# A change to a kernel

A Trainium2 kernel in Tile for eight cores. Each change is traced through the code before it is run; then its result is given, and at the end why.

## The inputs

From the reference program:

~~~python
kernel_name = 'mk_decoder_preln_d1_seqx_r4_b41b0b'
~~~

The reference program's inputs, by name, type and shape, before any split over the cores:

~~~text
x: bfloat16 [2, 512, 512]
ctx_2048: bfloat16 [2, 1024, 512]
L0_attn_Wq: bfloat16 [512, 512]
L0_attn_Wk: bfloat16 [512, 512]
L0_attn_Wv: bfloat16 [512, 512]
L0_attn_Wo: bfloat16 [512, 512]
L0_attn_gamma: bfloat16 [32]
L0_attn_beta: bfloat16 [32]
L0_xattn_Wq: bfloat16 [512, 512]
L0_xattn_bq: bfloat16 [512]
L0_xattn_Wkv: bfloat16 [512, 1024]
L0_xattn_bkv: bfloat16 [1024]
L0_xattn_Wp: bfloat16 [512, 512]
L0_xattn_bp: bfloat16 [512]
L0_ffn_gate_w: bfloat16 [8, 512]
L0_ffn_w1: bfloat16 [8, 352, 512]
L0_ffn_w2: bfloat16 [8, 352, 512]
L0_ffn_w3: bfloat16 [8, 512, 352]
L0_ffn_sw1: bfloat16 [704, 512]
L0_ffn_sw2: bfloat16 [704, 512]
L0_ffn_sw3: bfloat16 [512, 704]
~~~

## The kernel

This version passes the check below. Parts that the changes do not touch are left out, as marked.

~~~python
import math
import numpy as np
import ml_dtypes
import concourse.bass as bass
from concourse import mybir
F32 = mybir.dt.float32
# ... lines 7 to 12 stand in the diff
AX = mybir.AxisListType
ET = mybir.EngineType
GROUPS = [list(range(8))]
CORES = ("core_a", "core_b", "hbm")
LN255 = math.log(255.0)
QS = 1.0 / math.sqrt(32.0)
def input_shard_spec():
    return {
        "x": ("core_a", ("core_b", "hbm"), None),
        "ctx_2048": ("core_a", ("core_b", "hbm"), None),
        "L0_attn_Wq": (CORES, None),
        "L0_attn_Wk": (CORES, None),
        "L0_attn_Wv": (CORES, None),
        "L0_ffn_w1": (CORES, None, None),
        "L0_ffn_w2": (CORES, None, None),
        "L0_ffn_w3": (CORES, None, None),
    }
def _const_tables():
    p = np.arange(128)
    ident = np.eye(128)
    same = (p[:, None] // 32) == (p[None, :] // 32)
    cent = np.eye(128) - same / 32.0
    tri = (p[:, None] <= p[None, :]).astype(np.float64)
# ... lines 36 to 46 stand in the diff
    ctab, stab = _const_tables()
    cdram = nc.inline_tensor(ctab, name="ctab")
    sdram = nc.inline_tensor(stab, name="stab")
    def vcopy(out, in_):
        V.tensor_copy(out, in_)
    def scopy(out, in_):
        S.copy(out, in_)
    def exchange(cc, sem, out, in_, **pattern):
        inc = cc.remote_dma_broadcast_einops(out, in_, remote_sem=cc.sems[sem], **pattern)
        cc.wait_inc(cc.sems[sem], inc, acquire=[out])
    GATHER = dict(repeat="R p f -> S p R f")
    SWAP = dict(rearrange="R P S F -> S P R F")
    with (
        tc.sbuf_pool(name="w", bufs=1) as W,
        tc.sbuf_pool(name="wk", bufs=2) as K,
    ):
        lpool = tc.sbuf_pool(name="L", bufs=1)
        L = lpool.__enter__()
        xpool = tc.psum_pool(name="px", bufs=1)
        PX = xpool.__enter__()
        ppool = tc.psum_pool(name="p1", bufs=1)
        PS = ppool.__enter__()
        def pss(shape=(128, 2, 512), dt=F32):
            return PS.tile(list(shape), dt, name="s", tag="s", bufs=2)
        def psb(shape=(128, 512), dt=F32):
            return PS.tile(list(shape), dt, name="b", tag="b", bufs=3)
        def pst8():
            return psb((128, 8, 128), BF)
        def pso(shape=(128, 512)):
            return PX.tile(list(shape), F32, name="o", tag="o", bufs=1)
        def rstd(mv, n, name):
            rs = K.tile([128, n], F32, name=name, bufs=1)
            V.tensor_scalar(rs[:], mv, 1e-5, None, ALU.add)
            G.tensor_tensor(rs[:], rs[:], mhalf[:, 0:n], ALU.pow)
            return rs
        def ln_row(src, name):
            st = K.tile([128, 6], F32, name=name + "st", bufs=1)
            mv = K.tile([128, 2], F32, name=name + "mv", bufs=1)
            V.bn_stats(st[:], src)
            V.bn_aggr(mv[:], st[:])
            return mv, rstd(mv[:, 1:2], 1, name + "rs")
        def transpose4(src, name, copy, get):
            ps = get()
            for i in range(4):
                P.transpose(ps[:, i, :], src[:, i * 128 : (i + 1) * 128], ident)
            o = W.tile([128, 4, 128], BF, name=name)
            copy(o[:], ps[:, 0:4, :])
            return o
        xnA = L.tile([128, 8, 512], BF, name="xnA")
        vamall = W.tile([128, 8, 4], F32, name="vamall")
        KT = W.tile([128, 8, 4, 256], BF, name="KT", tag="KT")
        VA = W.tile([128, 8, 2, 512], BF, name="VA", tag="VA")
        oA = W.tile([128, 8, 64], BF, name="oA")
        man = tc.manual_schedule(engines={ET.PE, ET.DVE, ET.Activation, ET.Pool, ET.SP})
        man.__enter__()
        col = tc.collective(
            replica_groups=GROUPS,
            shared_outs=[xnA[:], vamall[:], KT[:], VA[:], oA[:]],
            sems=5,
        )
        cc = col.__enter__()
        gb = W.tile([32, 2], BF, name="gb")
        S.dma_start(out=gb[:, 0:1], in_=ins["L0_attn_gamma"][:].unsqueeze(1))
        S.dma_start(out=gb[:, 1:2], in_=ins["L0_attn_beta"][:].unsqueeze(1))
        xown = W.tile([128, 512], BF, name="xown")
        D.dma_start(out=xown[:], in_=ins["x"][0])
        cons = W.tile([128, 516], BF, name="cons")
        S.dma_start(out=cons[:], in_=cdram[:, :])
        ident, cent, rep, bo = cons[:, 0:128], cons[:, 128:256], cons[:, 256:384], cons[:, 384:388]
        tri = cons[:, 388:516]
        w64 = L.tile([64, 3, 512], BF, name="w64")
        for i, n in enumerate(("L0_attn_Wq", "L0_attn_Wk", "L0_attn_Wv")):
            D.dma_start(out=w64[:, i, :], in_=ins[n][:, :])
        brow = W.tile([1, 2048], BF, name="brow")
        S.dma_start(out=brow[:, 0:1024], in_=ins["L0_xattn_bkv"][:].unsqueeze(0))
        cx = L.tile([128, 2, 512], BF, name="cx")
        D.dma_start(out=cx[:], in_=ins["ctx_2048"][0].rearrange("(a p) c -> p a c", p=128))
        wkv = L.tile([128, 4, 1024], BF, name="wkv")
# ... lines 125 to 135 stand in the diff
        ones = W.tile([1, 256], BF, name="ones")
        G.memset(ones[:], 1.0)
        wact = K.tile([1, 1], F32, name="wact", bufs=1)
        S.activation(wact[:], mhalf[0:1, 0:1], AF.Exp)
        wz = W.tile([128, 512], BF, name="wz")
        V.memset(wz[:], 0.0)
        def keep_warm(n, get):
            pw = get()
            for _ in range(n):
                P.matmul(pw[:], wz[:, 0:128], wz[:], start=True, stop=True)
        keep_warm(8, psb)
        mv, rs = ln_row(xown[:], "l1")
        pb = psb()
        P.matmul(pb[:, 0:2], rep[0:32, :], gb[:], start=True, stop=True)
        gcol = W.tile([128, 2], F32, name="gcol")
        bcol = W.tile([128, 1], BF, name="bcol")
        scopy(gcol[:], pb[:, 0:2])
        scopy(bcol[:], pb[:, 1:2])
        xn = L.tile([128, 512], BF, name="xn")
        V.tensor_scalar(xn[:], xown[:], mv[:, 0:1], rs[:], ALU.subtract, ALU.mult)
        ps = psb((128, 4, 128), BF)
        for i in range(4):
            P.transpose(ps[:, i, :], xn[:, i * 128 : (i + 1) * 128], ident)
        xnS = L.tile([128, 512], BF, name="xnS")
        vcopy(xnS[:], ps[:].rearrange("p a b -> p (a b)"))
# ... lines 161 to 168 stand in the diff
            t = pool.tile([128, 4, n], BF, name=name)
            eng.dma_start(out=t[:], in_=ins[name][:, :].rearrange("(a p) c -> p a c", p=128))
# ... lines 171 to 198 stand in the diff
        for i in range(8):
            P.transpose(ps[:, i, :], cx[:, i % 2, (i // 2) * 128 : (i // 2 + 1) * 128], ident)
        scopy(cxT[:].rearrange("p a (t b) -> p (a t) b", t=2), ps[:])
        wT = L.tile([128, 3, 4, 64], BF, name="wT")
        ps = pss()
        psv = ps[:].rearrange("p a (m c o) -> p (a m) c o", m=2, c=4)
        for m in range(3):
            for c in range(4):
                P.matmul(psv[:, m, c, :], w64[:, m, c * 128 : (c + 1) * 128], (cent if m < 2 else ident)[0:64, 0:64], start=True, stop=True)
        scopy(wT[:], psv[:, 0:3, :, :])
        pb = psb()
        P.matmul(pb[:, 0:1], cent, bcol[:], start=True, stop=True)
        betac = W.tile([128, 1], F32, name="betac")
        scopy(betac[:], pb[:, 0:1])
        kq = L.tile([128, 2, 512], BF, name="kq")
        kqi = L.tile([128, 2, 512], I16, name="kqi")
        am = K.tile([128, 2, 16], F32, name="am", bufs=1)
        iv = K.tile([128, 2, 16], F32, name="iv", bufs=1)
        pks = []
        for c in range(2):
            pk = psb()
            pks.append(pk[:].rearrange("p (h d) -> p h d", d=32))
            P.matmul(pk[:], ones[:, 0:128], brow[:, 0:512], start=True, stop=False)
            for a in range(4):
                P.matmul(pk[:], cxT[:, a, c * 128 : (c + 1) * 128], wkv[:, a, 0:512], start=False, stop=a == 3)
            V.tensor_reduce(am[:, c, :], pks[c], AX.X, ALU.max, apply_absolute_value=True)
        V.tensor_scalar(am[:], am[:], 1.0 / 127.0, 1e-8, ALU.mult, ALU.max)
        V.reciprocal(iv[:], am[:])
        for c in range(2):
            V.tensor_tensor(kqi[:, c, :].rearrange("p (h d) -> p h d", d=32), pks[c], iv[:, c, :].unsqueeze(2).to_broadcast([128, 16, 32]), ALU.mult)
        G.tensor_tensor(
            kq[:].rearrange("p c (h d) -> p (c h) d", d=32),
            kqi[:].rearrange("p c (h d) -> p (c h) d", d=32),
            am[:].rearrange("p a b -> p (a b)").unsqueeze(2).to_broadcast([128, 32, 32]),
            ALU.mult,
        )
        ps = pss()
        for m in range(2):
            for c in range(4):
                for b in range(2):
                    P.matmul(ps[64 * b : 64 * b + 64, m, :], wT[:, m, c, :], xnA[:, 4 * b : 4 * b + 4, c * 128 : (c + 1) * 128], start=c == 0, stop=c == 3)
        qkT = L.tile([128, 2, 512], BF, name="qkT")
        sq = L.tile([128, 2, 512], BF, name="sq")
        S.activation(qkT[:, 0, :], ps[:, 0, :], AF.Identity, bias=betac[:], scale=1.0)
        V.tensor_scalar(qkT[:, 1, :], ps[:, 1, :], betac[:], None, ALU.add)
        pvv = pso()
        for blk in range(8):
            for c in range(4):
                P.matmul(pvv[:, blk * 64 : blk * 64 + 64], xnA[:, blk, c * 128 : (c + 1) * 128], wT[:, 2, c, :], start=c == 0, stop=c == 3)
        aT = [L.tile([128, 4, n], BF, name=f"aT{t}") for t, n in enumerate((512, 384, 384))]
        aTs = [aT[0][:], aT[1][:], aT[2][:, :, 0:256], aT[2][:, :, 256:384]]
        psc = {}
        def scores(k):
            psc[k] = (pss(), pss())
            for t, c in (((0, 0),), ((1, 0),), ((2, 0), (3, 256)))[k]:
                n = 512 - 128 * t
                for bh in (0, 2, 1, 3):
                    r = slice(32 * bh, 32 * bh + 32)
                    P.matmul(psc[k][bh // 2][:, bh % 2, c : c + n], qkT[r, 1, t * 128 : (t + 1) * 128], qkT[r, 0, t * 128 : 512], start=True, stop=True)
        def square(k, i):
            n = 512 if k == 0 else 384
            S.activation(aT[k][:, 2 * i : 2 * i + 2, :], psc[k][i][:, :, 0:n], AF.Square)
        def causal(t):
            m = aTs[t][:, :, 0:128]
            V.tensor_tensor(m, m, tri.unsqueeze(1).to_broadcast([128, 4, 128]), ALU.mult)
# ... lines 264 to 272 left out
        for m in range(2):
            V.tensor_tensor(sq[:, m, :], qkT[:, m, :], qkT[:, m, :], ALU.mult)
        pv = psb()
        for m in range(2):
            for t in range(4):
                P.matmul(pv[:, 16 * m + 4 * t : 16 * m + 4 * t + 4], sq[:, m, t * 128 : (t + 1) * 128], bo, start=True, stop=True)
        ve = L.tile([128, 2, 4, 4], F32, name="ve")
        V.tensor_scalar(ve[:].rearrange("p a b c -> p (a b c)"), pv[:, 0:32], 1e-5, None, ALU.add)
        rkv = L.tile([128, 4, 4], F32, name="rkv")
        V.reciprocal(rkv[:], ve[:, 1, :, :])
        den0 = L.tile([128, 2, 4, 2], F32, name="den0")
        for b in range(2):
            V.tensor_scalar(den0[:, b], ve[:, 0, :, 2 * b : 2 * b + 2], 32e-5, None, ALU.mult)
        vx = L.tile([128, 4, 4, 33], BF, name="vx")
        for b in range(2):
            V.tensor_tensor(
                vx[:, :, 2 * b : 2 * b + 2, 0:32],
                pvv[:, 256 * b : 256 * b + 256].rearrange("p (t h d) -> p t h d", t=4, h=2),
                rkv[:, :, 2 * b : 2 * b + 2].unsqueeze(3).to_broadcast([128, 4, 2, 32]),
                ALU.mult,
            )
        vcopy(vx[:, :, :, 32:33], rkv[:].unsqueeze(3))
        vam = W.tile([128, 4], F32, name="vam")
        vT = L.tile([128, 4, 256], F32, name="vT")
        pvTs = []
        def values(half):
            pvT = psb((128, 2, 256))
            pvTs.append(pvT)
            for a in range(2):
                j = 2 * half + a
                P.matmul(pvT[:, a, :], brow[:, 512 + j * 128 : 640 + j * 128], ones[:], start=True, stop=False)
                for c in range(4):
                    P.matmul(pvT[:, a, :], wkv[:, c, 512 + j * 128 : 640 + j * 128], cxT[:, c, :], start=False, stop=c == 3)
            V.tensor_reduce(vam[:, 2 * half : 2 * half + 2], pvT[:], AX.X, ALU.max, apply_absolute_value=True)
        values(0)
        scores(1)
        square(1, 0)
        square(1, 1)
        causal(0)
        values(1)
        exchange(cc, 1, vamall[:], vam[:], **GATHER)
        scores(2)
        square(2, 0)
        square(2, 1)
        for half in range(2):
            S.copy(vT[:, 2 * half : 2 * half + 2, :], pvTs[half][:])
        causal(1)
        causal(2)
        causal(3)
        pav = pss()
        for tq in range(4):
            weighted(tq)
        o1 = L.tile([128, 2, 4, 2, 32], BF, name="o1")
        pov = pav[:, :, 0:264].rearrange("p a (x d) -> p a x d", d=33)
        den = K.tile([128, 2, 8], F32, name="den", bufs=1)
        V.tensor_tensor(den[:], pov[:, :, :, 32], den0[:].rearrange("p a t h -> p a (t h)"), ALU.add)
        V.reciprocal(den[:], den[:])
        V.tensor_tensor(o1[:].rearrange("p b t h d -> p b (t h) d"), pov[:, :, :, 0:32], den[:].unsqueeze(3).to_broadcast([128, 2, 8, 32]), ALU.mult)
        exchange(cc, 4, oA[:], o1[:].rearrange("p b t h d -> p (b t) (h d)"), **SWAP)
        ksl = W.tile([128, 4, 256], BF, name="ksl")
        ps = pst8()
        for i in range(8):
            P.transpose(ps[:, i, :], kq[:, i % 2, (i // 2) * 128 : (i // 2 + 1) * 128], ident)
        scopy(ksl[:].rearrange("p a (t b) -> p (a t) b", t=2), ps[:])
        exchange(cc, 2, KT[:].rearrange("p r a b -> p r (a b)"), ksl[:].rearrange("p a b -> p (a b)"), **GATHER)
        vs = K.tile([128, 4], F32, name="vs", bufs=1)
        vi = K.tile([128, 4], F32, name="vi", bufs=1)
        V.tensor_reduce(vs[:], vamall[:].rearrange("p r j -> p j r"), AX.X, ALU.max)
        V.tensor_scalar(vs[:], vs[:], 1.0 / 127.0, 1e-8, ALU.mult, ALU.max)
        V.reciprocal(vi[:], vs[:])
        vqi = L.tile([128, 4, 256], I16, name="vqi")
        vq = L.tile([128, 4, 256], BF, name="vq")
        for j in range(4):
# ... lines 346 to 379 stand in the diff
        ps = pst8()
        for i in range(8):
            P.transpose(ps[:, i, :], vq[:, i % 4, bass.ds(i // 4, 128, step=2)], ident)
        scopy(vsl[:].rearrange("p c (j b) -> p (c j) b", j=4), ps[:])
        exchange(cc, 3, VA[:].rearrange("p r a b -> p r (a b)"), vsl[:].rearrange("p a b -> p (a b)"), **GATHER)
        col.__exit__(None, None, None)
        py = pso()
        P.matmul(py[:], ident, xown[:], start=True, stop=False)
        for j in range(4):
            P.matmul(py[:], o1T[:, j, :], woT[:, j, :], start=False, stop=j == 3)
        mv, rs = ln_row(py[:], "l2")
        x1 = W.tile([128, 512], F32, name="x1")
        ffn_w12(1, (scopy, scopy))
        scopy(x1[:], py[:])
        xn2 = W.tile([128, 512], BF, name="xn2")
        V.tensor_scalar(xn2[:], py[:], mv[:, 0:1], rs[:], ALU.subtract, ALU.mult)
        xn2T = transpose4(xn2[:], "xn2T", vcopy, pst8)
        pq = pso()
        P.matmul(pq[:], ones[:, 0:128], brow[:, 1024:1536], start=True, stop=False)
        for a in range(4):
            P.matmul(pq[:], xn2T[:, a, :], wq2[:, a, :], start=False, stop=a == 3)
        ffn_w3((scopy, scopy))
        pqv = pq[:].rearrange("p (h d) -> p h d", d=32)
        qam = K.tile([128, 16], F32, name="qam", bufs=1)
        qiv = K.tile([128, 16], F32, name="qiv", bufs=1)
        qqi = W.tile([128, 16, 32], I16, name="qqi")
        qn = W.tile([128, 16, 32], BF, name="qn")
        qzv = qz[:].rearrange("p (j g) q -> p j g q", g=4)
        V.tensor_reduce(qam[:], pqv, AX.X, ALU.max, apply_absolute_value=True)
        V.tensor_scalar(qam[:], qam[:], QS / 127.0, 1e-8, ALU.mult, ALU.max)
        V.reciprocal(qiv[:], qam[:])
        V.tensor_scalar(qiv[:], qiv[:], -QS, None, ALU.mult)
        def quantise(a, b, eng):
            V.tensor_tensor(qqi[:, a:b, :], pqv[:, a:b, :], qiv[:, a:b].unsqueeze(2).to_broadcast([128, b - a, 32]), ALU.mult)
            eng.tensor_tensor(qn[:, a:b, :], qqi[:, a:b, :], qam[:, a:b].unsqueeze(2).to_broadcast([128, b - a, 32]), ALU.mult)
        def spread(a, b, get):
            ps = get()
            for i in range(a // 4, b // 4):
                P.transpose(ps[:, i - a // 4, :], qn[:, 4 * i : 4 * i + 4, :].rearrange("p h d -> p (h d)"), ident)
            for g in range(4):
                r = slice(32 * g, 32 * g + 32)
                (vcopy if g < 2 else scopy)(qzv[r, a // 4 : b // 4, g, :], ps[r, 0 : (b - a) // 4, :])
        quantise(0, 4, V)
        spread(0, 4, pst8)
        quantise(4, 16, G)
        gT = W.tile([128, 4, 8], BF, name="gT")
        ps = pst8()
        for a in range(4):
            P.transpose(ps[:, a, 0:8], gwn[:, a * 128 : (a + 1) * 128], ident[0:8, 0:8])
        vcopy(gT[:], ps[:, 0:4, 0:8])
        ppool.__exit__(None, None, None)
# ... lines 431 to 444 stand in the diff
        PIECES = ((4, 2), (6, 2), (0, 4))
        SLOTS, FIRST = {2: 2, 4: 2}, 1
        sp, mn, es, rTs, pts, raws = {}, {}, {}, {}, {}, {}
        def st_S(h, x):
            if h > 15:
                return
            r0, n = PIECES[x]
            ps = PS.tile([128, n, 256], F32, name=f"S{n}", tag=f"S{n}", bufs=SLOTS[n])
            for u in range(n // 2):
                P.matmul(ps[:, 2 * u : 2 * u + 2, :], qz[:, h, :], KT[:, r0 + 2 * u : r0 + 2 * u + 2, h // 4, :], start=True, stop=True)
            sp[h, x] = ps
        def st_red(h, x):
            if h > 15:
                return
            prev = mn.get(h)
            mn[h] = K.tile([128, 1], F32, name="mn", bufs=8)
            junk = K.tile([128, PIECES[x][1] * 256], BF, name="junk", bufs=1)
            V.tensor_scalar(
                junk[:], sp[h, x][:].rearrange("p a b -> p (a b)"), LN255, 3.0e38 if prev is None else prev[:], ALU.add, ALU.min, accum_out=mn[h][:]
            )
        def st_exp(h, x):
            if h not in es:
                es[h] = K.tile([128, 8, 256], U8, name="e", bufs=3)
            r0, n = PIECES[x]
            S.activation(es[h][:, r0 : r0 + n, :].rearrange("p a b -> p (a b)"), sp[h, x][:].rearrange("p a b -> p (a b)"), AF.Exp, bias=mn[h][:], scale=-1.0, accum_out=acc[:, h, x : x + 1])
        def st_T(h, half):
            if h < 0:
                return
            pt = PS.tile([128, 4, 128], BF, name="t", tag="t", bufs=1)
            for i in range(4):
                P.transpose(pt[:, i, :], es[h][:, 4 * half + i, :].bitcast(BF), ident)
            pts[h, half] = pt
        def st_ev(h, half, copy):
            if h < 0:
                return
            raw = K.tile([128, 4, 128], U16, name="raw", bufs=3)
            copy(raw[:], pts[h, half][:].bitcast(U16))
            raws[h, half] = raw
        def st_un(h, half):
            if h < 0:
                return
            rT = K.tile([128, 4, 2, 128], BF, name="rT", bufs=3)
            G.tensor_copy(rT[:], raws[h, half][:].bitcast(U8).rearrange("p r (q b) -> p r b q", b=2))
            rTs[h, half] = rT
        def st_PV(h, half):
            if h < 0:
                return
            for i in range(8):
                P.matmul(po[:, h * 32 : h * 32 + 32], rTs[h, half][:, i // 2, i % 2, :], VA[:, 4 * half + i // 2, i % 2, h * 32 : h * 32 + 32], start=half == FIRST and i == 0, stop=half != FIRST and i == 7)
        for x in (2, 0, 1):
            st_S(0, x)
            st_red(0, x)
        st_S(1, 2)
        po = pso()
        for h in range(16):
            st_exp(h, 0)
            st_T(h - 1, 0)
            st_red(h + 1, 2)
            st_S(h + 1, 0)
            st_ev(h - 1, 0, vcopy)
            st_un(h - 1, 0)
            st_exp(h, 1)
            st_red(h + 1, 0)
            st_PV(h - 1, 1)
            st_S(h + 1, 1)
            st_T(h, 1)
            st_exp(h, 2)
            st_red(h + 1, 1)
            st_ev(h, 1, scopy)
            if h == 0:
                spread(4, 16, lambda: PS.tile([128, 4, 128], BF, name="t", tag="t", bufs=1))
            st_un(h, 1)
            st_S(h + 2, 2)
            st_PV(h - 1, 0)
        st_T(15, 0)
        st_ev(15, 0, vcopy)
        st_un(15, 0)
        st_PV(15, 1)
        st_PV(15, 0)
        rsum = K.tile([128, 16], F32, name="rsum", bufs=1)
        V.tensor_reduce(rsum[:], acc[:], AX.X, ALU.add)
        V.reciprocal(rsum[:], rsum[:])
        o2 = W.tile([128, 512], BF, name="o2")
        V.tensor_tensor(
            o2[:].rearrange("p (h d) -> p h d", d=32),
            po[:].rearrange("p (h d) -> p h d", d=32),
            rsum[:].unsqueeze(2).to_broadcast([128, 16, 32]),
            ALU.mult,
        )
        ppool.__exit__(None, None, None)
        xpool.__exit__(None, None, None)
        man.__exit__(None, None, None)
# ... lines 537 to 543 stand in the diff
            return PS.tile(list(shape), F32, name="o", tag="o", bufs=1)
        o2T = transpose4(o2[:], "o2T", vcopy, pst)
        py = pso()
        P.matmul(py[:], ones[:, 0:128], brow[:, 1536:2048], start=True, stop=False)
        for j in range(4):
            P.matmul(py[:], o2T[:, j, :], wp2[:, j, :], start=False, stop=j == 3)
        x2 = W.tile([128, 512], F32, name="x2")
        V.tensor_tensor(x2[:], py[:], x1[:], ALU.add)
        mv, rs = ln_row(x2[:], "l3")
        x3f = W.tile([128, 512], F32, name="x3f")
        xhl = W.tile([128, 2, 512], BF, name="xhl")
        V.tensor_scalar(xhl[:, 0, :], x2[:], mv[:, 0:1], rs[:], ALU.subtract, ALU.mult)
# ... lines 556 to 631 stand in the diff
~~~

## The check

Each version is built for the chip and then run in the instruction-level simulator with its race detector on. The run must end, and the outputs must be finite and agree with the reference within bounds. A version can fail by a data race, a semaphore race, a deadlock, NaN or inf, wrong values, a read of memory that it has not written, or a refusal by the build. The simulator fills memory that was never written with NaN and refuses most reads of bytes that still belong to an earlier tile. Tile gives a tile its slot at its first write; tiles of one tag take their slots in the order in which the code first writes them, while other ready work may be reordered; a deadlock over slots is found when the kernel is built.

## Change 1, to the kernel above

~~~diff
--- before.py
+++ after.py
@@ -7,6 +7,7 @@
 BF = mybir.dt.bfloat16
 U16 = mybir.dt.uint16
 U8 = mybir.dt.uint8
+I32 = mybir.dt.int32
 I16 = mybir.dt.int16
 AF = mybir.ActivationFunctionType
 ALU = mybir.AluOpType
@@ -36,11 +37,9 @@
     bo = ((p[:, None] // 32) == np.arange(4)[None, :]) / 32.0
     rep = np.zeros((128, 128))
     rep[:32] = np.arange(32)[:, None] == (p[None, :] % 32)
-    sel = np.zeros((8, 8, 128))
-    for e in range(8):
-        sel[e, e, :] = 1.0
+    slot = np.broadcast_to(np.arange(1, 129)[None, :], (128, 128))
     c = np.concatenate([ident, cent, rep, bo, tri], axis=1)
-    return c.astype(ml_dtypes.bfloat16), sel.reshape(8, 1024).astype(ml_dtypes.bfloat16)
+    return c.astype(ml_dtypes.bfloat16), slot.astype(ml_dtypes.bfloat16)
 def kernel(tc, ins, outs):
     nc = tc.nc
     V, S, P, G, D = nc.vector, nc.scalar, nc.tensor, nc.gpsimd, nc.sync
@@ -125,11 +124,12 @@
         wkvd = ins["L0_xattn_Wkv"][:, :].rearrange("(a p) c -> p a c", p=128)
         D.dma_start(out=wkv[:, :, 0:512], in_=wkvd[:, :, 0:512])
         pid = D.partition_id()
-        r32 = pid * 32
-        rx = (pid // 2) * 112 + 256
-        ch = (pid % 2) * 256
+        sh = (pid // 4) * 352
+        sc = (pid % 4) * 128
         mhalf = W.tile([128, 8], F32, name="mhalf")
         G.memset(mhalf[:], -0.5)
+        eul = W.tile([128, 8], F32, name="eul")
+        G.memset(eul[:], math.e)
         warm = W.tile([128, 1], F32, name="warm")
         G.tensor_tensor(warm[:], mhalf[:, 0:1], mhalf[:, 0:1], ALU.mult)
         G.tensor_tensor(warm[:], warm[:], mhalf[:, 0:1], ALU.pow)
@@ -161,8 +161,8 @@
         exchange(cc, 0, xnA[:], xnS[:], **GATHER)
         qz = W.tile([128, 16, 128], BF, name="qz")
         G.memset(qz[:], 0.0)
-        fsl = W.tile([128, 5312], BF, name="fsl")
-        G.memset(fsl[96:128, 5056:5312], 0.0)
+        fsl = W.tile([128, 5440], BF, name="fsl")
+        G.memset(fsl[96:128, 4800:5440], 0.0)
         gate = K.tile([1, 8], BF, name="gate", bufs=1)
         D.dma_start(out=gate[:], in_=xnS[0:1, 0:8])
         def load_w(name, n, eng, pool):
@@ -171,28 +171,24 @@
             return t
         D.dma_start(out=wkv[:, :, 512:1024], in_=wkvd[:, :, 512:1024])
         wo1n = load_w("L0_attn_Wo", 512, D, L)
-        wq2 = load_w("L0_xattn_Wq", 512, D, W)
+        wq2 = load_w("L0_xattn_Wq", 512, D, L)
         D.dma_start(out=brow[:, 1024:1536], in_=ins["L0_xattn_bq"][:].unsqueeze(0))
-        f1n = L.tile([128, 3, 512], BF, name="f1n")
-        f2n = L.tile([128, 3, 512], BF, name="f2n")
-        f3n = L.tile([128, 4, 384], BF, name="f3n")
-        f1x = L.tile([112, 256], BF, name="f1x")
-        f2x = L.tile([112, 256], BF, name="f2x")
-        f3x = L.tile([128, 2, 112], BF, name="f3x")
-        for t, tx, a, b in ((f1n, f1x, "L0_ffn_w1", "L0_ffn_sw1"), (f2n, f2x, "L0_ffn_w2", "L0_ffn_sw2")):
-            D.dma_start(out=t[:, 0:2, :], in_=ins[a][0, 0:256, :].rearrange("(a p) c -> p a c", p=128))
-            D.dma_start(out=t[0:96, 2, :], in_=ins[a][0, 256:352, :])
-            D.dma_start(out=t[96:128, 2, :], in_=ins[b][bass.ds(r32, 32), :])
-            D.dma_start(out=tx[:], in_=ins[b][bass.ds(rx, 112), bass.ds(ch, 256)])
-        D.dma_start(out=f3n[:, :, 0:352], in_=ins["L0_ffn_w3"][0].rearrange("(a p) c -> p a c", p=128))
-        D.dma_start(out=f3n[:, :, 352:384], in_=ins["L0_ffn_sw3"][:, bass.ds(r32, 32)].rearrange("(a p) c -> p a c", p=128))
-        D.dma_start(out=f3x[:], in_=ins["L0_ffn_sw3"][bass.ds(ch, 256), bass.ds(rx, 112)].rearrange("(a p) c -> p a c", p=128))
+        f1n = L.tile([128, 3, 640], BF, name="f1n")
+        f2n = L.tile([128, 3, 640], BF, name="f2n")
+        f3n = L.tile([128, 5, 352], BF, name="f3n")
+        for t, a, b in ((f1n, "L0_ffn_w1", "L0_ffn_sw1"), (f2n, "L0_ffn_w2", "L0_ffn_sw2")):
+            D.dma_start(out=t[:, 0:2, 0:512], in_=ins[a][0, 0:256, :].rearrange("(a p) c -> p a c", p=128))
+            D.dma_start(out=t[0:96, 2, 0:512], in_=ins[a][0, 256:352, :])
+            D.dma_start(out=t[:, 0:2, 512:640], in_=ins[b][bass.ds(sh, 256), bass.ds(sc, 128)].rearrange("(a p) c -> p a c", p=128))
+            D.dma_start(out=t[0:96, 2, 512:640], in_=ins[b][bass.ds(sh + 256, 96), bass.ds(sc, 128)])
+        D.dma_start(out=f3n[:, 0:4, :], in_=ins["L0_ffn_w3"][0].rearrange("(a p) c -> p a c", p=128))
+        D.dma_start(out=f3n[:, 4, :], in_=ins["L0_ffn_sw3"][bass.ds(sc, 128), bass.ds(sh, 352)])
         wp2 = load_w("L0_xattn_Wp", 512, D, W)
         D.dma_start(out=brow[:, 1536:2048], in_=ins["L0_xattn_bp"][:].unsqueeze(0))
         gwn = W.tile([8, 512], BF, name="gwn")
         D.dma_start(out=gwn[:], in_=ins["L0_ffn_gate_w"][:, :])
-        sel = W.tile([8, 8, 128], BF, name="sel")
-        D.dma_start(out=sel[:].rearrange("p a b -> p (a b)"), in_=sdram[:, :])
+        slot = W.tile([128, 128], BF, name="slot")
+        D.dma_start(out=slot[:], in_=sdram[:, :])
         V.tensor_scalar(w64[:, 0:2, :], w64[:, 0:2, :], gcol[0:64, 0:1], None, ALU.mult)
         cxT = L.tile([128, 4, 256], BF, name="cxT")
         ps = pst8()
@@ -346,34 +342,36 @@
             V.tensor_scalar(vqi[:, j, :], vT[:, j, :], vi[:, j : j + 1], None, ALU.mult)
         for j in range(4):
             V.tensor_scalar(vq[:, j, :], vqi[:, j, :], vs[:, j : j + 1], None, ALU.mult)
-        woT = W.tile([128, 4, 512], BF, name="woT")
+        woT = L.tile([128, 4, 512], BF, name="woT")
         for half in range(2):
             ps = pst8()
             for i in range(8):
                 P.transpose(ps[:, i, :], wo1n[:, i % 4, (2 * half + i // 4) * 128 : (2 * half + i // 4 + 1) * 128], ident)
             scopy(woT[:, 2 * half : 2 * half + 2, :].rearrange("p a (t b) -> p (a t) b", t=4), ps[:])
+        ROWS = (128, 128, 96)
         def ffn_w12(m, copies):
-            src, srx = ((f1n, f1x), (f2n, f2x))[m]
+            src, o = (f1n, f2n)[m], 1760 * m
             for half in range(2):
-                ps = pst8()
-                for i in range(6):
-                    P.transpose(ps[:, i, :], src[:, i % 3, (2 * half + i // 3) * 128 : (2 * half + i // 3 + 1) * 128], ident)
-                P.transpose(ps[:, 6, 0:112], srx[:, half * 128 : (half + 1) * 128], ident[0:112, 0:112])
-                o = 1760 * m + 768 * half
-                copies[half](fsl[:, o : o + 768], ps[:, 0:6, :].rearrange("p a b -> p (a b)"))
-                o = 1760 * m + 1536 + 112 * half
-                copies[half](fsl[:, o : o + 112], ps[:, 6, 0:112])
+                ps = psb((128, 1024), BF)
+                n = 0
+                for a, i in [(2 * half + a, i) for a in range(2) for i in range(3)] + ([(4, 0)], [(4, 1), (4, 2)])[half]:
+                    w = ROWS[i]
+                    P.transpose(ps[:, n : n + w], src[0:w, i, a * 128 : (a + 1) * 128], ident[0:w, 0:w])
+                    n += w
+                copies[half](fsl[:, o : o + n], ps[:, 0:n])
+                o += n
         def ffn_w3(copies):
-            for half in range(2):
-                ps = pst8()
-                for i in range(6):
-                    j = 6 * half + i
-                    P.transpose(ps[:, i, :], f3n[:, j % 4, (j // 4) * 128 : (j // 4 + 1) * 128], ident)
-                P.transpose(ps[0:112, 6, :], f3x[:, half, :], ident)
-                o = 3520 + 768 * half
-                copies[half](fsl[:, o : o + 768], ps[:, 0:6, :].rearrange("p a b -> p (a b)"))
-                o = 5056 + 128 * half
-                copies[half](fsl[0:112, o : o + 128], ps[0:112, 6, :])
+            ps = psb((128, 1024), BF)
+            for j in range(8):
+                P.transpose(ps[:, j * 128 : (j + 1) * 128], f3n[:, j % 4, (j // 4) * 128 : (j // 4 + 1) * 128], ident)
+            copies[0](fsl[:, 3520:4544], ps[:])
+            ps = psb((128, 1024), BF)
+            for j in range(2):
+                P.transpose(ps[:, j * 128 : (j + 1) * 128], f3n[:, 4, j * 128 : (j + 1) * 128], ident)
+            for j in range(5):
+                P.transpose(ps[0:96, 256 + j * 128 : 384 + j * 128], f3n[:, j, 256:352], ident)
+            copies[1](fsl[:, 4544:4800], ps[:, 0:256])
+            copies[1](fsl[0:96, 4800:5440], ps[0:96, 256:896])
         ffn_w12(0, (scopy, scopy))
         o1T = transpose4(oA[:].rearrange("p a b -> p (a b)"), "o1T", vcopy, pst8)
         vsl = W.tile([128, 2, 512], BF, name="vsl")
@@ -431,14 +429,22 @@
         lpool.__exit__(None, None, None)
         fpool = tc.sbuf_pool(name="F", bufs=1)
         F = fpool.__enter__()
-        FA = F.tile([128, 8, 5312], BF, name="FA")
+        FA = F.tile([128, 8, 5440], BF, name="FA")
         with tc.collective(replica_groups=GROUPS, shared_outs=[FA[:]], sems=1) as cc:
             exchange(cc, 0, FA[:], fsl[:], **GATHER)
-        w12 = FA[:, :, 0:3520].rearrange("p r (m x) -> p r m x", m=2)
-        w12m = w12[:, :, :, 0:1536].rearrange("p r m (c i) -> p r m c i", c=4)
-        w12x = w12[:, :, :, 1536:1760].rearrange("p r m (c i) -> p r m c i", c=2)
-        w3m = FA[:, :, 3520:5056].rearrange("p r (i c) -> p r i c", i=3)
-        w3x = FA[0:112, :, 5056:5312]
+        W12OFF = (0, 352, 832, 1184)
+        def w12(e, m, a, i):
+            o = 1760 * m + W12OFF[a] + 128 * i
+            return FA[:, e, o : o + 128]
+        def w12s(g, m, a, i):
+            o = 1760 * m + (704, 1536, 1664)[i]
+            return FA[:, 4 * g + a, o : o + ROWS[i]]
+        def w3(e, i, a, b):
+            o = 3520 + 512 * i if i < 2 else 4800
+            return FA[0 : ROWS[i], e, o + a : o + b]
+        def w3s(g, i, a, b):
+            o = 4544 + 128 * i if i < 2 else 5312
+            return FA[0 : ROWS[i], 4 * g + a // 128 : 4 * g + b // 128, o : o + 128]
         ppool = tc.psum_pool(name="p2", bufs=1)
         PS = ppool.__enter__()
         acc = W.tile([128, 16, 3], F32, name="acc")
@@ -537,7 +543,7 @@
         ppool = tc.psum_pool(name="p3", bufs=1)
         PS = ppool.__enter__()
         def pss(shape=(128, 2, 512), dt=F32):
-            return PS.tile(list(shape), dt, name="s", tag="s", bufs=3)
+            return PS.tile(list(shape), dt, name="s", tag="s", bufs=2)
         def pst(shape=(128, 8, 128), dt=BF):
             return PS.tile(list(shape), dt, name="t", tag="t", bufs=1)
         def pso(shape=(128, 512)):
@@ -556,76 +562,140 @@
         V.tensor_scalar(x3f[:], x2[:], mv[:, 0:1], rs[:], ALU.subtract, ALU.mult)
         V.tensor_tensor(xhl[:, 1, :], x3f[:], xhl[:, 0, :], ALU.subtract)
         x3T = transpose4(xhl[:, 0, :], "x3T", vcopy, pst)
-        x3L = transpose4(xhl[:, 1, :], "x3L", scopy, pst)
-        pg = pso()
-        for i in range(8):
-            P.matmul(pg[:, 0:8], (x3T if i < 4 else x3L)[:, i % 4, :], gT[:, i % 4, :], start=i == 0, stop=i == 7)
-        m8 = K.tile([128, 8], F32, name="m8", bufs=1)
-        V.max(m8[:], pg[:, 0:8])
-        nm = K.tile([128, 1], F32, name="nm", bufs=1)
-        V.tensor_scalar(nm[:], m8[:, 0:1], -1.0, None, ALU.mult)
-        pe = K.tile([128, 8], F32, name="pe", bufs=1)
-        psm = K.tile([128, 1], F32, name="psm", bufs=1)
-        S.activation(pe[:], pg[:, 0:8], AF.Exp, bias=nm[:], scale=1.0, accum_out=psm[:])
-        V.reciprocal(psm[:], psm[:])
-        comb = K.tile([128, 8], F32, name="comb", bufs=1)
-        combh = K.tile([128, 8], BF, name="combh", bufs=1)
-        V.tensor_scalar(comb[:], pg[:, 0:8], m8[:, 1:2], psm[:], ALU.is_ge, ALU.mult)
-        V.tensor_tensor(combh[:], comb[:], pe[:], ALU.mult)
-        ps = pst()
-        P.transpose(ps[0:8, 0, :], combh[:], ident)
-        combT = K.tile([8, 128], BF, name="combT", bufs=1)
-        vcopy(combT[:], ps[0:8, 0, :])
-        combB = K.tile([128, 8, 128], BF, name="combB", bufs=1)
-        for half in range(2):
-            pcb = PS.tile([128, 4, 128], F32, name="t", tag="t", bufs=1)
-            for i in range(4):
-                P.matmul(pcb[:, i, :], sel[:, 4 * half + i, :], combT[:], start=True, stop=True)
-            scopy(combB[:, 4 * half : 4 * half + 4, :], pcb[:])
-        hs = {}
-        def ffn_h(e):
+        def shared_h(g, ph, m):
+            for i in range(3):
+                for a in range(4):
+                    P.matmul(ph[0 : ROWS[i], m, i * 128 : (i + 1) * 128], w12s(g, m, a, i), x3T[:, a, :], start=a == 0, stop=a == 3)
+        def gated(ph, name):
+            sl = K.tile([128, 3, 128], BF, name="sl", bufs=2)
+            hT = W.tile([128, 3, 128], BF, name=name)
+            for r, c in ((128, slice(0, 2)), (96, slice(2, 3))):
+                S.activation(sl[0:r, c, :], ph[0:r, 0, 0:384].rearrange("p (i t) -> p i t", i=3)[:, c, :], AF.Silu)
+                V.tensor_tensor(hT[0:r, c, :], sl[0:r, c, :], ph[0:r, 1, 0:384].rearrange("p (i t) -> p i t", i=3)[:, c, :], ALU.mult)
+            return hT
+        def route():
+            x3L = transpose4(xhl[:, 1, :], "x3L", scopy, pst)
+            pg = pso()
+            for i in range(8):
+                P.matmul(pg[:, 0:8], (x3T if i < 4 else x3L)[:, i % 4, :], gT[:, i % 4, :], start=i == 0, stop=i == 7)
+            return pg
+        def choose(pg):
+            m8 = K.tile([128, 8], F32, name="m8", bufs=1)
+            V.max(m8[:], pg[:, 0:8])
+            mask = K.tile([128, 8], BF, name="mask", bufs=1)
+            V.tensor_scalar(mask[:], pg[:, 0:8], m8[:, 1:2], None, ALU.is_ge)
+            lg = K.tile([128, 8], F32, name="lg", bufs=1)
+            V.tensor_scalar(lg[:], pg[:, 0:8], m8[:, 0:1], None, ALU.subtract)
+            return mask, lg
+        def place(mask):
+            pp = pst((128, 8), F32)
+            P.matmul(pp[:], tri, mask[:], start=True, stop=True)
+            posm = K.tile([128, 8], BF, name="posm", bufs=1)
+            V.tensor_tensor(posm[:], pp[:], mask[:], ALU.mult)
+            pc = pst((1, 8), F32)
+            P.matmul(pc[:], tri[:, 127:128], mask[:], start=True, stop=True)
+            cnt = K.tile([1, 1], I32, name="cnt", bufs=1)
+            V.tensor_reduce(cnt[:], pc[:], AX.X, ALU.max)
+            return posm, cnt
+        def weigh(mask, lg):
+            pe = K.tile([128, 8], F32, name="pe", bufs=1)
+            psm = K.tile([128, 1], F32, name="psm", bufs=1)
+            G.tensor_tensor(pe[:], eul[:], lg[:], ALU.pow)
+            V.tensor_reduce(psm[:], pe[:], AX.X, ALU.add)
+            V.reciprocal(psm[:], psm[:])
+            combh = K.tile([128, 8], BF, name="combh", bufs=1)
+            V.scalar_tensor_tensor(combh[:], pe[:], psm[:], mask[:], ALU.mult, ALU.mult)
+            return combh
+        def dispatch(k, posm):
+            oh = K.tile([128, 8, 64], BF, name="oh", bufs=2)
+            V.tensor_tensor(
+                oh[:], slot[:, 64 * k : 64 * k + 64].unsqueeze(1).to_broadcast([128, 8, 64]), posm[:].unsqueeze(2).to_broadcast([128, 8, 64]), ALU.is_equal
+            )
+            xg = W.tile([128, 4, 4, 128], BF, name="xg")
+            for p in range(4):
+                px = PS.tile([128, 4, 128], F32, name="u", tag="u", bufs=2)
+                for a in range(4):
+                    P.matmul(px[:, a, :], xhl[:, 0, a * 128 : (a + 1) * 128], oh[:, 2 * p : 2 * p + 2, :], start=True, stop=True)
+                (vcopy if p % 2 == 0 else scopy)(xg[:, p, :, :], px[:])
+            return oh, xg
+        def returns(oh, combh):
+            ohc = K.tile([128, 8, 64], BF, name="ohc", bufs=1)
+            V.tensor_tensor(ohc[:], oh[:], combh[:].unsqueeze(2).to_broadcast([128, 8, 64]), ALU.mult)
+            ps = PS.tile([128, 4, 128], BF, name="u", tag="u", bufs=2)
+            for p in range(4):
+                P.transpose(ps[:, p, :], ohc[:, 2 * p : 2 * p + 2, :].rearrange("p e s -> p (e s)"), ident)
+            ohT = W.tile([128, 4, 128], BF, name="ohT")
+            vcopy(ohT[:], ps[:])
+            return ohT
+        def expert_h(p, xg):
             ph = pss([128, 2, 512])
+            phv = ph[:, :, 0:384].rearrange("p m (i e s) -> p m i e s", i=3, e=2)
             for m in range(2):
-                for ic in range(3):
-                    for cc in range(4):
-                        P.matmul(ph[:, m, ic * 128 : (ic + 1) * 128], w12m[:, e, m, cc, ic * 128 : (ic + 1) * 128], x3T[:, cc, :], start=cc == 0, stop=cc == 3)
-            sl = K.tile([128, 384], BF, name="sl", bufs=2)
-            S.activation(sl[:], ph[:, 0, 0:384], AF.Silu)
-            hT = W.tile([128, 3, 128], BF, name=f"hT{e}")
-            V.tensor_tensor(hT[:].rearrange("p a b -> p (a b)"), sl[:], ph[:, 1, 0:384], ALU.mult)
-            V.tensor_tensor(hT[:, 0:2, :], hT[:, 0:2, :], combB[:, e, :].unsqueeze(1).to_broadcast([128, 2, 128]), ALU.mult)
-            V.tensor_tensor(hT[0:96, 2, :], hT[0:96, 2, :], combB[0:96, e, :], ALU.mult)
-            hs[e] = hT
-        def ffn_hx():
-            ph = pss([128, 2, 512])
-            for m in range(2):
-                for p in range(4):
-                    for cc in range(4):
-                        P.matmul(ph[0:112, m, p * 128 : (p + 1) * 128], w12x[:, 2 * p + cc // 2, m, cc % 2, :], x3T[:, cc, :], start=cc == 0, stop=cc == 3)
-            sl = K.tile([112, 512], BF, name="slx", bufs=1)
-            S.activation(sl[:], ph[0:112, 0, :], AF.Silu)
-            hT = W.tile([112, 4, 128], BF, name="hTx")
-            V.tensor_tensor(hT[:].rearrange("p a b -> p (a b)"), sl[:], ph[0:112, 1, :], ALU.mult)
-            hs["x"] = hT
+                for i in range(3):
+                    for e in range(2):
+                        for a in range(4):
+                            P.matmul(phv[:, m, i, e, :], w12(2 * p + e, m, a, i), xg[:, p, a, 64 * e : 64 * e + 64], start=a == 0, stop=a == 3)
+            return gated(ph, f"hT{p}")
+        def expert_y(p, hT, ranges):
+            yS = W.tile([128, 512], BF, name=f"yS{p}")
+            for j, (a, b) in enumerate(ranges):
+                pu = PS.tile([128, b - a], F32, name="u", tag="u", bufs=2)
+                for i in range(3):
+                    for e in range(2):
+                        P.matmul(pu[64 * e : 64 * e + 64, :], hT[0 : ROWS[i], i, 64 * e : 64 * e + 64], w3(2 * p + e, i, a, b), start=i == 0, stop=i == 2)
+                (scopy if (p + j) % 2 == 0 else vcopy)(yS[:, a:b], pu[:])
+            return yS
+        HALVES = ((0, 256), (256, 512))
         oA2, oB2 = (W.tile([128, 8, 256], BF, name=f"oall{c}", tag=("KT", "VA")[c]) for c in range(2))
         x3 = W.tile([128, 2, 256], BF, name="x3")
-        def ffn_y(c):
-            py = pso((128, 256)) if c == 0 else PS.tile([128, 256], F32, name="t", tag="t", bufs=1)
-            for p in range(4):
-                P.matmul(py[:], hs["x"][:, p, :], w3x[:, 2 * p + c, :], start=p == 0, stop=False)
-            for e in range(8):
-                for ic in range(3):
-                    P.matmul(py[:], hs[e][:, ic, :], w3m[:, e, ic, c * 256 : (c + 1) * 256], start=False, stop=e == 7 and ic == 2)
-            V.tensor_tensor(x3[:, c, :], py[:], x2[:, c * 256 : (c + 1) * 256], ALU.add)
-            o = (oA2, oB2)[c]
-            exchange(cc, c, o[:], x3[:, c, :], **GATHER)
-            D.dma_start(out=outs[0][:, :, c * 256 : (c + 1) * 256].rearrange("b (t p) c -> p (b t) c", p=128), in_=o[:])
         with tc.manual_schedule(engines={ET.PE}):
-            ffn_hx()
-            for e in range(8):
-                ffn_h(e)
+            ph = [pss((128, 2, 512)) for _ in range(2)]
+            shared_h(0, ph[0], 0)
+            pg = route()
+            shared_h(0, ph[0], 1)
+            mask, lg = choose(pg)
+            shared_h(1, ph[1], 0)
+            posm, cnt = place(mask)
+            shared_h(1, ph[1], 1)
+            combh = weigh(mask, lg)
+            hsh = [gated(ph[g], f"hs{g}") for g in range(2)]
+            oh, xg = dispatch(0, posm)
+            hT = [expert_h(0, xg), expert_h(1, xg)]
+            ohT = returns(oh, combh)
+            py = [pso((128, 256)), pst((128, 256), F32)]
+            for c, (a, b) in enumerate(HALVES):
+                for g in range(2):
+                    for i in range(3):
+                        P.matmul(py[c][:], hsh[g][0 : ROWS[i], i, :], w3s(g, i, a, b), start=g == 0 and i == 0, stop=False)
+            ys = [expert_y(0, hT[0], ((0, 512),))]
+            hT.append(expert_h(2, xg))
+            ys.append(expert_y(1, hT[1], ((0, 512),)))
+            hT.append(expert_h(3, xg))
+            ys.append(expert_y(2, hT[2], ((0, 512),)))
+            def back(p, c):
+                a, b = HALVES[c]
+                P.matmul(py[c][:], ohT[:, p, :], ys[p][:, a:b], start=False, stop=p == 3)
+            for p in range(2):
+                for c in range(2):
+                    back(p, c)
+            ys.append(expert_y(3, hT[3], HALVES))
+            over = nc.values_load(cnt[0:1, 0:1], min_val=0, max_val=128)
+            with tc.If(over > 64):
+                oh2, xg2 = dispatch(1, posm)
+                ohT2 = returns(oh2, combh)
+                for p in range(4):
+                    y2 = expert_y(p, expert_h(p, xg2), ((0, 512),))
+                    pu = PS.tile([128, 512], F32, name="u", tag="u", bufs=2)
+                    P.matmul(pu[:], ohT2[:, p, :], y2[:], start=True, stop=True)
+                    V.tensor_tensor(x2[:], x2[:], pu[:], ALU.add)
+            for c in range(2):
+                back(2, c)
             with tc.collective(replica_groups=GROUPS, shared_outs=[oA2[:], oB2[:]], sems=2) as cc:
-                ffn_y(0)
-                ffn_y(1)
+                for c, (a, b) in enumerate(HALVES):
+                    back(3, c)
+                    V.tensor_tensor(x3[:, c, :], py[c][:], x2[:, a:b], ALU.add)
+                    o = (oA2, oB2)[c]
+                    exchange(cc, c, o[:], x3[:, c, :], **GATHER)
+                    D.dma_start(out=outs[0][:, :, a:b].rearrange("b (t p) c -> p (b t) c", p=128), in_=o[:])
         ppool.__exit__(None, None, None)
         fpool.__exit__(None, None, None)
~~~

### Trace

1. The diff, hunk by hunk.
 - `I32` is added. `_const_tables` returns `slot` (each row 1..128) instead of `sel`.
 - `r32, rx, ch` become `sh, sc`. `eul` [128,8] F32 is filled with e by Pool.
 - `fsl` grows from 5312 to 5440 columns, and its memset moves to rows 96:128, columns 4800:5440.
 - `wq2` moves from W to L. `f1n`, `f2n` are [128,3,640], `f3n` is [128,5,352], and the `x` tiles go. `slot` is loaded from `sdram`.
 - `woT` moves to L. `ffn_w12` and `ffn_w3` pack by rows 128, 128, 96.
 - `FA` grows, with accessors `w12, w12s, w3, w3s`.
 - In pool p3, tag `s` drops to two buffers and a new tag `u` has two.
 - The dense FFN becomes routing, gather by one-hot matrix, 64 slots per expert, and a `tc.If(over > 64)` second pass.

2. Packing. In `ffn_w12`, half 0 places a=0,1 (352 each, 0..704) and then `(4,0)` at 704..832. Half 1 places a=2 at 832, a=3 at 1184, `(4,1)` at 1536 and `(4,2)` at 1664..1760. `W12OFF = (0, 352, 832, 1184)` and `(704, 1536, 1664)` match. The largest piece is 928 of 1024 bf16 columns, which is one 2 KiB bank. The transposes write unit-step runs of 128 or 96, even and word-aligned, as the Trainium skill's PSUM page requires for 2-byte transposes.

3. Does `w12` with i=2 read foreign columns? It takes 128 columns where only 96 belong to the block, for example 608..736 for a=1, and 3200..3328 for m=1, a=3. Those columns are all written, so output rows 96..127 are finite, and `gated` reads only `ph[0:96` for i=2. The spill has no effect.

4. `ffn_w3`: j=0..7 fill 3520..4544 as 512·i+128·a. The shared pair fills 4544..4800. The 96-row pieces fill 4800..5440 on rows 0:96, with j=4 at 5312. `w3` and `w3s` use exactly these offsets, and rows 96:128 come from the memset.

5. Shared weights: of `L0_ffn_sw1` and `L0_ffn_sw2` core r=4g+a holds rows 352g..352g+352 and columns 128a..128a+128, and of `L0_ffn_sw3` rows 128a..128a+128 and columns 352g..352g+352. `FA[:, 4 * g + a, ...]` pairs with `x3T[:, a, :]`, and `w3s` picks cores 4g+a//128 for output columns. The last core has sh=352 and sc=384, ending at 704 and 512. Rows 96:128 of block 2 of `f1n` are unwritten, but `src[0:w, i, ...]` reads only 96.

6. Lifetimes of moved tiles: `wq2` is last read by `pq`, and `woT` by `py`, both before `lpool.__exit__`. The moves remove 8192 bytes from W. `FA` adds 2048, and the new FFN tiles roughly replace the eight `hT`, `hTx`, `combB` and `sel`. Growth is small, so no exact sum is needed.

7. PSUM in p3: `s` takes 2×2 banks, `t` 1, `o` 1 and `u` 2, which makes 8. Do the rotating tags close? Tag `t` runs o2T, x3T, x3L, pp, pc and then `py[1]`; nothing in the printed code takes `t` after it. Tag `o` runs the earlier `py`, `pg`, then `py[0]`; `pg`'s readers all stand in `choose`, ahead of `py[0]`. The two `ph` tiles are freed by `gated` before `expert_h` writes. No PSUM cycle appears.

8. Accumulation: `py[c]` opens once with `g == 0 and i == 0`, in its own bank, and closes at p=3. In `expert_y` the two groups e=0,1 are open together in one bank, but at partitions 0..63 and 64..127, hence different quadrants; the PSUM page makes such groups independent.

9. Routing values: `tri` gives inclusive counts. `posm` is at most 128, exact in bf16, and unrouted tokens hold 0, which no slot value equals. `pe = e**(pg - max)` sums to the softmax denominator. `cnt` is the largest of eight counts, on partition 0. Pool operands `eul, lg, pe` all lie in SBUF, and each VectorE instruction has one PSUM input at most.

10. SBUF slots across the `If`. W is `bufs=1`. Repeated names share slots in this code: `K.tile([128, 1], F32, name="mn", bufs=8)` is called for every piece of sixteen heads. Inside the `If`, `dispatch(1, posm)` makes a second `xg`. The first `xg` is read by `expert_h(0..3)`, all issued before the `If`, so that slot frees. `oh` has two buffers. `hT{p}` is read by `expert_y(p, hT[p], ...)`, also before the `If`.

11. Does `ohT` free? `ohT2 = returns(oh2, combh)` runs `ohT = W.tile([128, 4, 128], BF, name="ohT")` again, a second tile on a one-slot tag. The first is read by `P.matmul(py[c][:], ohT[:, p, :], ys[p][:, a:b], ...)`. `back(0..1, c)` stands before the `If`, but `back(2, c)` and `back(3, c)` stand after it. The release of the first `ohT` therefore depends on matmuls that follow the block.

12. Could those matmuls go first? `with tc.manual_schedule(engines={ET.PE}):` fixes PE in code order, and the block holds PE work of its own (`dispatch(1)`'s matmuls, `returns`' transposes). The `If` is scheduled as one unit, so nothing from outside enters it. The `vcopy(ohT[:], ps[:])` inside needs a slot that only frees after `back(3, 1)`, and `back(2, 0)` cannot be issued until the block is done. That is a cycle.

13. The same holds for `yS{p}`: inside the block `y2` is named `yS2` and `yS3` again, while `ys[2]` and `ys[3]` are still to be read by `back(2, c)` and `back(3, c)`. Whether 64 is ever exceeded at run time is irrelevant, because the block is built regardless.

14. Tail: `x2` is updated in the block and read afterwards by the final add, a tracked dependency. The two exchanges use separate semaphores, `cc.sems[0]` and `cc.sems[1]`, as the removed `ffn_y` did.

15. Weighing: layout, routing, PSUM and lifetimes elsewhere close. The one-slot `ohT`, and likewise `yS2` and `yS3`, are rewritten in the `If` while their first tiles wait for readers behind it on PE. This is certain on every schedule, so the build is expected to find a slot deadlock before any simulation.

Verdict before the run: it deadlocks (chance of passing: 6 in 100).

### Result

The version deadlocked.

~~~text
concourse.bass_interp.DeadlockException: Deadlock detected!
Tile ohT_2044 (needed by I-2009, BassTileConditionalBlock from kernel.py::683) is waiting for a slot of tag 'ohT' (without tag= or offset=, a tile's tag is its name) of pool 'w' (bufs=1); all of that tag's slots are held by ohT_1821.
If the tiles on a line above must be live at the same time, raise bufs= for their tag or give some of them another tag.
Core 0, ins I-2314, InstMatmult from kernel.py::677 deadlocked waiting for instruction I-2009, BassTileConditionalBlock from kernel.py::683 to start in instruction I-2314
Core 0, ins I-2315, InstMatmult from kernel.py::677 deadlocked waiting for instruction I-2314, InstMatmult from kernel.py::677 to start in instruction I-2315
Core 0, ins I-2318, InstMatmult from kernel.py::677 deadlocked waiting for instruction I-2315, InstMatmult from kernel.py::677 to start in instruction I-2318
Core 0, ins I-2319, InstTensorTensor from kernel.py::696 deadlocked waiting for instruction I-2318, InstMatmult from kernel.py::677 to complete in instruction I-2319
Core 0, ins I-2319, InstTensorTensor from kernel.py::696 deadlocked waiting for instruction I-2313, InstTensorTensor from kernel.py::690 to complete in instruction I-2319
Core 0, ins I-2320, InstRemoteDMABroadcastHostgenTriggerAnt from kernel.py::54 deadlocked waiting for instruction I-2319, InstTensorTensor from kernel.py::696 to complete in instruction I-2320
Core 0, ins I-2321, InstRemoteWaitInc from kernel.py::55 deadlocked waiting for instruction I-2320, InstRemoteDMABroadcastHostgenTriggerAnt from kernel.py::54 to complete in instruction I-2321
Core 0, ins I-2322, InstDMACopy from kernel.py::699 deadlocked waiting for instruction I-2321, InstRemoteWaitInc from kernel.py::55 to complete in instruction I-2322
Core 0, ins I-2323, InstMatmult from concourse/ke
~~~

## Why change 1 failed

Another version passed the same check. Against the failing version (the hunks that bear on the fault; 4 others are left out):

~~~diff
--- before.py
+++ after.py
@@ -618,13 +618,13 @@
                     P.matmul(px[:, a, :], xhl[:, 0, a * 128 : (a + 1) * 128], oh[:, 2 * p : 2 * p + 2, :], start=True, stop=True)
                 (vcopy if p % 2 == 0 else scopy)(xg[:, p, :, :], px[:])
             return oh, xg
-        def returns(oh, combh):
+        def returns(oh, combh, name):
             ohc = K.tile([128, 8, 64], BF, name="ohc", bufs=1)
             V.tensor_tensor(ohc[:], oh[:], combh[:].unsqueeze(2).to_broadcast([128, 8, 64]), ALU.mult)
             ps = PS.tile([128, 4, 128], BF, name="u", tag="u", bufs=2)
             for p in range(4):
                 P.transpose(ps[:, p, :], ohc[:, 2 * p : 2 * p + 2, :].rearrange("p e s -> p (e s)"), ident)
-            ohT = W.tile([128, 4, 128], BF, name="ohT")
+            ohT = W.tile([128, 4, 128], BF, name=name)
             vcopy(ohT[:], ps[:])
             return ohT
         def expert_h(p, xg):
@@ -636,8 +636,8 @@
                         for a in range(4):
                             P.matmul(phv[:, m, i, e, :], w12(2 * p + e, m, a, i), xg[:, p, a, 64 * e : 64 * e + 64], start=a == 0, stop=a == 3)
             return gated(ph, f"hT{p}")
-        def expert_y(p, hT, ranges):
-            yS = W.tile([128, 512], BF, name=f"yS{p}")
+        def expert_y(p, hT, ranges, name="yS"):
+            yS = W.tile([128, 512], BF, name=f"{name}{p}")
             for j, (a, b) in enumerate(ranges):
                 pu = PS.tile([128, b - a], F32, name="u", tag="u", bufs=2)
                 for i in range(3):
@@ -661,7 +661,7 @@
             hsh = [gated(ph[g], f"hs{g}") for g in range(2)]
             oh, xg = dispatch(0, posm)
             hT = [expert_h(0, xg), expert_h(1, xg)]
-            ohT = returns(oh, combh)
+            ohT = returns(oh, combh, "ohT")
             py = [pso((128, 256)), pst((128, 256), F32)]
             for c, (a, b) in enumerate(HALVES):
                 for g in range(2):
@@ -682,9 +682,9 @@
             over = nc.values_load(cnt[0:1, 0:1], min_val=0, max_val=128)
             with tc.If(over > 64):
                 oh2, xg2 = dispatch(1, posm)
-                ohT2 = returns(oh2, combh)
+                ohT2 = returns(oh2, combh, "ohT2")
                 for p in range(4):
-                    y2 = expert_y(p, expert_h(p, xg2), ((0, 512),))
+                    y2 = expert_y(p, expert_h(p, xg2), ((0, 512),), "yT")
                     pu = PS.tile([128, 512], F32, name="u", tag="u", bufs=2)
                     P.matmul(pu[:], ohT2[:, p, :], y2[:], start=True, stop=True)
                     V.tensor_tensor(x2[:], x2[:], pu[:], ALU.add)
~~~

`W` is opened with `bufs=1`, and without `tag=` or `offset=` a tile's tag is its name, so `returns` puts every `ohT = W.tile([128, 4, 128], BF, name="ohT")` into one slot. The first call fills it before the branch. The second, `ohT2 = returns(oh2, combh)`, stands inside `with tc.If(over > 64):`, which is scheduled as one unit.

The first tile is still to be read by `back(2, c)` and `back(3, c)`, which follow the block. `tc.manual_schedule(engines={ET.PE})` keeps PE in code order, and the block contains PE work, so those matmuls wait for the block while the block waits for the slot. The message shows both edges: `ohT_2044`, needed by I-2009, the conditional block, finds the slot held by `ohT_1821`; matmul I-2314 waits for I-2009 to start.

The same shape holds for `yS2` and `yS3`, written again in the block while `ys[2]` and `ys[3]` await `back`. The message does not name them.

The repair gives `returns` a name argument and passes `"ohT2"`, and gives `expert_y` the name `"yT"` inside the block. The block's `ohT2` and `yT` tiles then have their own slots, and the tiles that still share one, such as `xg` and `hT{p}`, have all their earlier readers before the block, so nothing in the block waits on a later reader. This cures the cycle. The deciding rule, one slot per tag in a `bufs=1` pool where the tile passes no `bufs=` of its own, comes from the message and the code.

On a chip. The build stops while the instructions are being ordered, so no program exists and nothing reaches a chip.

The trace in hindsight. Steps 11 and 12 decided it, and the message confirms both edges of the cycle. Step 13's second fault is real in the code, not run separately; the passing version lacks it, since the block's tiles there are `yT0` to `yT3`.

Step 6's figure for the moves is right: `wq2` and `woT` are each 4·512·2 = 4096 bytes a partition, 8192 together. It leaves out that `fsl`, in the same pool, grows by 256. Its "the new FFN tiles roughly replace" the old ones does not hold: the eight `hT`, `hTx`, `combB` and `sel` take 11264 bytes a partition, while `xg`, the four `yS`, the four `hT`, the two `hs`, `ohT`, `oh`, `ohc` and `slot` take 17152. The message names a slot of one tag, not the space.

To carry over. When a helper that allocates from a one-buffer pool, with no `bufs=` of its own on the tile, is called again inside a conditional block, list every reader of its first tile: if one stands after the block on an engine kept in code order, and the block contains work on that engine, the second call needs another tag or slot, or that reader has to move ahead of the block.
